# Rework of the waits ahead of the GpSimd selects and of the Vector engine's score merge, probability normalisation and layer-norm statistics

A Trainium2 kernel in raw Bass, reviewed for correctness before it was run.

## The reference

~~~python
import numpy as np
import jax
import jax.numpy as jnp
def _softmax(x, axis=-1):
    return jax.nn.softmax(x, axis=axis)
def _gelu(x):
    return jax.nn.gelu(x, approximate=True)
def _silu(x):
    return jax.nn.silu(x)
def _sigmoid(x):
    return jax.nn.sigmoid(x)
def _layernorm(x, axis=-1, eps=1e-05):
    m = jnp.mean(x, axis=axis, keepdims=True)
    v = jnp.var(x, axis=axis, keepdims=True)
    return (x - m) / jnp.sqrt(v + eps)
def _scatter_add(tgt, idx, src, axis=0):
    return tgt.at[idx].add(src)
def _segment_sum(src, seg, n):
    return jax.ops.segment_sum(src, seg, n)
kernel_name = 'mk_seq_preln_d1_jaxref_r4_b99a35'
def setup_inputs(seed: int=0):
    np.random.seed(seed)
    _w = jnp.asarray
    def _L0_attn_setup():
        import jax, jax.numpy as jnp
        import numpy as np
        DIM, H, KV, HD, WIN = (256, 16, 4, 64, 128)
        EPS = 1e-06
        def rmsnorm(x, w, eps=EPS):
            return x * jax.lax.rsqrt(jnp.mean(x * x, axis=-1, keepdims=True) + eps) * w
        key = jax.random.key(seed)
        ks = jax.random.split(key, 7)
        B, T = (4, 512)
        s = 0.02
        return {'x': jax.random.normal(ks[0], (B, T, DIM), dtype=jnp.float32), 'wq': jax.random.normal(ks[1], (H * HD, DIM), dtype=jnp.float32) * s, 'wk': jax.random.normal(ks[2], (KV * HD, DIM), dtype=jnp.float32) * s, 'wv': jax.random.normal(ks[3], (KV * HD, DIM), dtype=jnp.float32) * s, 'wo': jax.random.normal(ks[4], (DIM, H * HD), dtype=jnp.float32) * s, 'q_norm_w': jnp.ones((HD,), dtype=jnp.float32), 'k_norm_w': jnp.ones((HD,), dtype=jnp.float32)}
    _L0_attn_in = _L0_attn_setup()
    def _L0_ffn_setup():
        import jax, jax.numpy as jnp
        import numpy as np
        key = jax.random.key(seed)
        ks = jax.random.split(key, 5)
        B, S, D_in, D_out, E, R = (4, 256, 256, 256, 8, 16)
        x = jax.random.normal(ks[0], (B, S, D_in), dtype=jnp.float32)
        weight = jax.random.normal(ks[1], (D_out, D_in), dtype=jnp.float32) / np.sqrt(D_in)
        gate_w = jax.random.normal(ks[2], (E, D_in), dtype=jnp.float32) / np.sqrt(D_in)
        lora_U = jax.random.normal(ks[3], (E, R, D_in), dtype=jnp.float32) / np.sqrt(D_in)
        lora_V = jax.random.normal(ks[4], (E, D_out, R), dtype=jnp.float32) / np.sqrt(R)
        return {'x': x, 'weight': weight, 'gate_w': gate_w, 'lora_U': lora_U, 'lora_V': lora_V}
    _L0_ffn_in = _L0_ffn_setup()
    _d = {'L0_attn_x': _L0_attn_in['x'], 'L0_attn_wq': _L0_attn_in['wq'], 'L0_attn_wk': _L0_attn_in['wk'], 'L0_attn_wv': _L0_attn_in['wv'], 'L0_attn_wo': _L0_attn_in['wo'], 'L0_attn_q_norm_w': _L0_attn_in['q_norm_w'], 'L0_attn_k_norm_w': _L0_attn_in['k_norm_w'], 'L0_ffn_weight': _L0_ffn_in['weight'], 'L0_ffn_gate_w': _L0_ffn_in['gate_w'], 'L0_ffn_lora_U': _L0_ffn_in['lora_U'], 'L0_ffn_lora_V': _L0_ffn_in['lora_V']}
    _x0 = _d['L0_attn_x']
    _d['L0_attn_x'] = jax.random.normal(jax.random.fold_in(jax.random.key(seed), 1), (32, 512, 256), dtype=_x0.dtype)
    del _x0
    return _d
def reference(L0_attn_x, L0_attn_wq, L0_attn_wk, L0_attn_wv, L0_attn_wo, L0_attn_q_norm_w, L0_attn_k_norm_w, L0_ffn_weight, L0_ffn_gate_w, L0_ffn_lora_U, L0_ffn_lora_V):
    def _L0_attn_ref(x, wq, wk, wv, wo, q_norm_w, k_norm_w):
        import jax, jax.numpy as jnp
        import numpy as np
        DIM, H, KV, HD, WIN = (256, 16, 4, 64, 128)
        EPS = 1e-06
        def rmsnorm(x, w, eps=EPS):
            return x * jax.lax.rsqrt(jnp.mean(x * x, axis=-1, keepdims=True) + eps) * w
        B, T, D = x.shape
        rep = H // KV
        q = (x @ wq.T).reshape(B, T, H, HD)
        k = (x @ wk.T).reshape(B, T, KV, HD)
        v = (x @ wv.T).reshape(B, T, KV, HD)
        q = rmsnorm(q, q_norm_w)
        k = rmsnorm(k, k_norm_w)
        k = jnp.repeat(k, rep, axis=2)
        v = jnp.repeat(v, rep, axis=2)
        scores = jnp.einsum('bqhd,bkhd->bhqk', q, k) / jnp.sqrt(jnp.float32(HD))
        i = jnp.arange(T)[:, None]
        j = jnp.arange(T)[None, :]
        mask = (i >= j) & (i - j < WIN)
        scores = jnp.where(mask, scores, -jnp.inf)
        attn = jax.nn.softmax(scores, axis=-1)
        y = jnp.einsum('bhqk,bkhd->bqhd', attn, v).reshape(B, T, H * HD)
        return y @ wo.T
    def _L0_ffn_ref(x, weight, gate_w, lora_U, lora_V):
        import jax, jax.numpy as jnp
        import numpy as np
        scaling = 1.0 / lora_U.shape[1]
        B, S, D_in = x.shape
        xt = x.reshape(-1, D_in)
        gate = jax.nn.softmax(xt @ gate_w.T, axis=-1)
        base = xt @ weight.T
        t = jnp.einsum('nh,erh->ner', xt, lora_U)
        lora = jnp.einsum('ne,eor,ner->no', gate, lora_V, t)
        out = base + scaling * lora
        return out.reshape(B, S, -1)
    x = L0_attn_x
    x = x + _L0_attn_ref(_layernorm(x, axis=-1), L0_attn_wq, L0_attn_wk, L0_attn_wv, L0_attn_wo, L0_attn_q_norm_w, L0_attn_k_norm_w)
    x = x + _L0_ffn_ref(_layernorm(x, axis=-1), L0_ffn_weight, L0_ffn_gate_w, L0_ffn_lora_U, L0_ffn_lora_V)
    return x
_drawn_inputs = setup_inputs
def setup_inputs(seed=0):
    import zlib
    import numpy as np
    out = dict(_drawn_inputs(seed))
    spreads = {'L0_attn_q_norm_w': (1.0, 0.6), 'L0_attn_k_norm_w': (1.0, 0.6)}
    factors = {'L0_ffn_gate_w': 3.823}
    for name, (base, spread) in spreads.items():
        noise = np.random.default_rng([zlib.crc32(name.encode()), seed]).standard_normal(out[name].shape)
        drawn = base * np.exp(spread * noise) if base else spread * noise
        out[name] = jnp.asarray(drawn.astype(out[name].dtype))
    for name, factor in factors.items():
        out[name] = (out[name] * factor).astype(out[name].dtype)
    return out
~~~

## The kernel before

This version passed the check below.

~~~python
import concourse.bass as bass
from concourse import mybir
from contextlib import ExitStack
F32 = mybir.dt.float32
F32R = mybir.dt.float32r
I32 = mybir.dt.int32
ALU = mybir.AluOpType
ACT = mybir.ActivationFunctionType
AX = mybir.AxisListType
P = 128
SEQS, SEQ_LEN, DIM = 32, 512, 256
HEADS, KV_HEADS, HD = 16, 4, 64
REP = HEADS // KV_HEADS
QDIM, KVDIM = HEADS * HD, KV_HEADS * HD
EXPERTS, RANK = 8, 16
ER = EXPERTS * RANK
FFN_OUT = DIM + ER + EXPERTS
KC = DIM // P
YC = QDIM // P
TPS = SEQ_LEN // P
TILES = SEQS * TPS
BANK = 512
LN_EPS, RMS_EPS = 1e-5, 1e-6
MASKED = -1e30
CONSTANTS = 7
class Tile:
    def __init__(self, j, k):
        self.j, self.k = j, k
    def __add__(self, d):
        return Tile(self.j, self.k + d)
    def __sub__(self, d):
        return Tile(self.j, self.k - d)
    @property
    def live(self):
        return not isinstance(self.j, int) or 0 <= TPS * self.j + self.k < TILES
    @property
    def slot(self):
        return self.k % TPS
    @property
    def par(self):
        return self.k % 2
    def count(self, per=1, more=0):
        return self.j * (TPS * per) + (self.k * per + more)
    def turn(self, ring):
        return self.j * (TPS // ring) + (self.k // ring + 1)
class Group:
    def __init__(self, tile, g):
        self.tile, self.g = tile + g // KV_HEADS, g % KV_HEADS
    @property
    def live(self):
        return self.tile.live
    @property
    def par(self):
        return self.g % 2
    def done(self, before=0):
        return self.tile.count(KV_HEADS, self.g + 1 - before)
    def prev_done(self):
        n, k = KV_HEADS * (TPS - 1), self.tile.k
        return self.tile.j * n + (k // TPS * n + (KV_HEADS * (k % TPS - 1) + self.g + 1 if k % TPS else 0))
def wait(eng, sem, value):
    if not isinstance(value, int) or value > 0:
        eng.wait_ge(sem, value)
def steps(eng, step):
    for T in range(-2, 1):
        step(Tile(0, T))
    with eng.Fori(0, TILES // TPS - 1) as j:
        for k in range(1, TPS + 1):
            step(Tile(j, k))
    for T in range(TILES - TPS + 1, TILES + 1):
        step(Tile(0, T))
def layer(nc, x, w_qkv, w_o, w_ffn, w_v, norm_w, out):
    ctx = ExitStack()
    with ctx:
        def sb(name, shape, dt=F32):
            return ctx.enter_context(nc.sbuf_tensor(name, shape, dt))
        def sem(name):
            return ctx.enter_context(nc.semaphore(name))
        wqkv_h, wqkv_l = (sb(f"wqkv_{n}", [P, KC, QDIM + 2 * KVDIM], F32R) for n in "hl")
        wo_h, wo_l = (sb(f"wo_{n}", [P, YC, DIM], F32R) for n in "hl")
        wffn_h, wffn_l = (sb(f"wffn_{n}", [P, KC, FFN_OUT], F32R) for n in "hl")
        wv_h, wv_l = (sb(f"wv_{n}", [P, 1, DIM], F32R) for n in "hl")
        w_plain = sb("w_plain", [P, KC * (QDIM + 2 * KVDIM)])
        nw = sb("nw", [P, 2])
        qk_w = sb("qk_w", [P, 1])
        ident, ident_r = sb("ident", [P, P]), sb("ident_r", [P, P], F32R)
        later_key = sb("later_key", [P, P])
        neg_later = sb("neg_later", [P, P])
        minus_half = sb("minus_half", [P, HEADS])
        xs = sb("xs", [P, TPS, DIM])
        x_stats, x_mv, x_ve, x_rstd = sb("x_stats", [P, 6]), sb("x_mv", [P, 2]), sb("x_ve", [P, 1]), sb("x_rstd", [P, 1])
        xn = sb("xn", [P, DIM])
        xT_h, xT_l = sb("xT_h", [P, KC, P], F32R), sb("xT_l", [P, KC, P], F32R)
        k_sq, k_ms, k_ve, k_r = sb("k_sq", [P, KVDIM]), sb("k_ms", [P, KV_HEADS]), sb("k_ve", [P, KV_HEADS]), sb("k_r", [P, KV_HEADS])
        q_sq = [sb(f"q_sq{n}", [P, BANK]) for n in range(2)]
        q_ms, q_ve, q_r = sb("q_ms", [P, HEADS]), sb("q_ve", [P, HEADS]), sb("q_r", [P, HEADS])
        k_nn = sb("k_nn", [P, KV_HEADS, 2, HD])
        q_n = sb("q_n", [P, HEADS, HD])
        q_hl = sb("q_hl", [P, HEADS, 2, HD], F32R)
        qT = sb("qT", [P, 2, HEADS, P], F32R)
        kT_h, kT_l = (sb(n, [P, KV_HEADS, (TPS + 1) * P], F32R) for n in ("kT_h", "kT_l"))
        vz_h, vz_l = (sb(n, [P, TPS, KV_HEADS, 3 * HD], F32R) for n in ("vz_h", "vz_l"))
        merged = sb("merged", [P, 2, REP, P])
        neg_max, den, rden = sb("neg_max", [P, 2, REP]), sb("den", [P, 2, REP]), sb("rden", [P, 2, REP])
        probs = sb("probs", [P, 2, REP, P])
        pT = sb("pT", [P, 2, 2, REP, P], F32R)
        pT_own, pT_prev = (sb(n, [P, 2, 2, REP, P], F32R) for n in ("pT_own", "pT_prev"))
        yT_h, yT_l = sb("yT_h", [P, YC, P], F32R), sb("yT_l", [P, YC, P], F32R)
        x1, hn = sb("x1", [P, DIM]), sb("hn", [P, DIM])
        h_stats, h_mv, h_ve, h_rstd = sb("h_stats", [P, 6]), sb("h_mv", [P, 2]), sb("h_ve", [P, 1]), sb("h_rstd", [P, 1])
        hT_h, hT_l = sb("hT_h", [P, KC, P], F32R), sb("hT_l", [P, KC, P], F32R)
        g_negmax, g_exp, g_den, g_rden, gate = sb("g_negmax", [P, 1]), sb("g_exp", [P, EXPERTS]), sb("g_den", [P, 1]), sb("g_rden", [P, 1]), sb("gate", [P, EXPERTS])
        tg = sb("tg", [P, EXPERTS, RANK])
        tgT_h, tgT_l = sb("tgT_h", [P, P], F32R), sb("tgT_l", [P, P], F32R)
        ob = sb("ob", [P, 2, DIM])
        ps_scores = ctx.enter_context(nc.psum_tensor("ps_scores", [P, REP, 2 * P], F32))
        ps_pT = ctx.enter_context(nc.psum_tensor("ps_pT", [P, REP, P], F32))
        ps_y = ctx.enter_context(nc.psum_tensor("ps_y", [P, BANK], F32))
        ps_post = ctx.enter_context(nc.psum_tensor("ps_post", [P, BANK], F32))
        ps_a, ps_b, ps_c = (ctx.enter_context(nc.psum_tensor(f"ps_{n}", [P, BANK], F32)) for n in "abc")
        s_w, s_nwl = sem("weights_loaded"), sem("norm_weights_loaded")
        s_wh, s_wl, s_const, s_ident_r, s_zero, s_nw = (sem(n) for n in ("weights_high", "weights_low", "constants_set", "ident_r_set", "zeros_set", "norm_product_set"))
        s_x = [sem(f"x_loaded{n}") for n in range(TPS)]
        s_xst, s_xmv, s_xve, s_xrstd, s_xn, s_xt, s_xth, s_xtl = (sem(n) for n in ("x_stats_done", "x_mean_done", "x_var_done", "x_rstd_done", "x_normed", "x_transposed", "xT_high", "xT_low"))
        s_kv, s_q = sem("kv_projected"), [sem(f"q{n}_projected") for n in range(2)]
        s_ksq, s_kms, s_kve, s_kr, s_kn = (sem(n) for n in ("k_squared", "k_summed", "k_mean_square", "k_rms_done", "k_normed"))
        s_vh, s_vl = sem("v_high"), sem("v_low")
        s_qsq, s_qms, s_qve, s_qr, s_qn, s_qh, s_ql = ([sem(f"q{n}_{what}") for n in range(2)] for what in ("squared", "summed", "mean_square", "rms_done", "normed", "high", "low"))
        s_kt, s_kth, s_ktl = sem("k_transposed"), sem("kT_high"), sem("kT_low")
        s_qt, s_qT = sem("q_transposed"), sem("qT_stored")
        s_s, s_own, s_merged, s_max, s_exp, s_rden, s_pn = (sem(n) for n in ("scores_done", "own_scores_copied", "scores_merged", "max_done", "exp_done", "rden_done", "probs_normed"))
        s_pt, s_ph, s_pl, s_po, s_pp, s_pv, s_yh, s_yl = (sem(n) for n in ("probs_transposed", "pT_high", "pT_low", "pT_own_done", "pT_prev_done", "pv_done", "yT_high", "yT_low"))
        s_o, s_x1, s_hst, s_hmv, s_hve, s_hrstd, s_hn, s_ht, s_hth, s_htl = (sem(n) for n in ("o_projected", "x1_done", "h_stats_done", "h_mean_done", "h_var_done", "h_rstd_done", "h_normed", "h_transposed", "hT_high", "hT_low"))
        s_ffn, s_gmax, s_gexp, s_grd, s_gate, s_tg, s_tt, s_tth, s_ttl, s_lv = (sem(n) for n in ("ffn_projected", "gate_max_done", "gate_exp_done", "gate_rden_done", "gate_done", "t_gated", "t_transposed", "tgT_high", "tgT_low", "lora_added"))
        s_ob = sem("out_ready")
        s_st = [sem(f"out_stored{n}") for n in range(2)]
        block = ctx.enter_context(nc.Block())
        WEIGHTS = [(w_qkv, wqkv_h, wqkv_l), (w_ffn, wffn_h, wffn_l), (w_o, wo_h, wo_l), (w_v, wv_h, wv_l)]
        def plain(h):
            _, c, n = h.shape
            return w_plain[:, 0:c * n].rearrange("p (c n) -> p c n", c=c)
        def constant_wait(eng):
            eng.wait_ge(s_const, CONSTANTS)
        @block.sync
        def _(sp):
            def load_x(tile):
                sp.dma_start(xs[:, tile.slot, :], x[bass.ds(tile.count(P), P), :]).then_inc(s_x[tile.slot], 16)
            load_x(Tile(0, 0))
            sp.dma_start(nw[:], norm_w).then_inc(s_nwl, 16)
            for n, (w, h, _low) in enumerate(WEIGHTS):
                if n:
                    sp.wait_ge(s_wl, n)
                sp.dma_start(plain(h), w.rearrange("(c p) n -> p c n", p=P)).then_inc(s_w, 16)
            load_x(Tile(0, 1))
            load_x(Tile(0, 2))
            def step(T):
                if (T + 3).live and T.k >= 0:
                    wait(sp, s_x1, T.count())
                    load_x(T + 3)
                if (T - 1).live:
                    sp.wait_ge(s_ob, T.count())
                    sp.dma_start(out[bass.ds((T - 1).count(P), P), :], ob[:, (T - 1).par, :]).then_inc(s_st[(T - 1).par], 16)
            steps(sp, step)
            for n in range(2):
                sp.wait_ge(s_st[n], 16 * (TILES // 2))
        @block.gpsimd
        def _(pool):
            pool.memset(ident[:], 0.0).then_inc(s_const, 1)
            pool.memset(later_key[:], 0.0).then_inc(s_const, 1)
            pool.memset(neg_later[:], 0.0).then_inc(s_const, 1)
            pool.memset(minus_half[:], -0.5).then_inc(s_const, 1)
            pool.wait_ge(s_const, 4)
            pool.affine_select(out=ident[:], in_=ident[:], compare_op=ALU.not_equal, fill=1.0, base=0,
                               pattern=[[-1, P]], channel_multiplier=1).then_inc(s_const, 1)
            for m, fill in ((later_key, 1.0), (neg_later, MASKED)):
                pool.affine_select(out=m[:], in_=m[:], compare_op=ALU.is_ge, fill=fill, base=0,
                                   pattern=[[-1, P]], channel_multiplier=1).then_inc(s_const, 1)
            def split_probs(G):
                if not G.live:
                    return
                b = G.par
                src = pT[:, b].bitcast(F32).rearrange("p a h q -> p (a h) q")
                constant_wait(pool)
                wait(pool, s_pl, G.done())
                wait(pool, s_pv, G.done(2))
                pool.affine_select(out=pT_own[:, b].rearrange("p a h q -> p (a h) q"), in_=src, compare_op=ALU.is_ge,
                                   fill=0.0, base=0, pattern=[[0, 2 * REP], [1, P]], channel_multiplier=-1).then_inc(s_po, 1)
                if G.tile.slot:
                    pool.affine_select(out=pT_prev[:, b].rearrange("p a h q -> p (a h) q"), in_=src, compare_op=ALU.is_gt,
                                       fill=0.0, base=0, pattern=[[0, 2 * REP], [-1, P]], channel_multiplier=1).then_inc(s_pp, 1)
            def power(tile, ready, out_, in_, done):
                if tile.live:
                    pool.wait_ge(ready, (tile + 1).count())
                    n = in_.shape[-1]
                    pool.tensor_tensor(out_, in_, minus_half[:, 0:n], ALU.pow).then_inc(done, 1)
            def step(T):
                split_probs(Group(T, 0))
                power(T + 1, s_qve[1], q_r[:, 8:16], q_ve[:, 8:16], s_qr[1])
                split_probs(Group(T, 1))
                power(T - 1, s_hve, h_rstd[:], h_ve[:], s_hrstd)
                power(T + 2, s_xve, x_rstd[:], x_ve[:], s_xrstd)
                split_probs(Group(T, 2))
                split_probs(Group(T, 3))
                power(T + 2, s_kve, k_r[:], k_ve[:], s_kr)
                power(T + 2, s_qve[0], q_r[:, 0:8], q_ve[:, 0:8], s_qr[0])
            steps(pool, step)
        @block.scalar
        def _(act):
            for n, (_w, h, _low) in enumerate(WEIGHTS):
                act.wait_ge(s_w, 16 * (n + 1))
                nc.scalar.activation(h[:], plain(h), ACT.Copy).then_inc(s_wh, 1)
            def high_probs(G):
                if G.live:
                    act.wait_ge(s_pt, G.done())
                    wait(act, s_po, G.done(2))
                    wait(act, s_pp, Group(G.tile, G.g - 2).prev_done())
                    nc.scalar.activation(pT[:, G.par, 0], ps_pT[:], ACT.Copy).then_inc(s_ph, 1)
            def exps(G):
                if G.live:
                    act.wait_ge(s_max, G.done())
                    wait(act, s_pt, G.done(2))
                    for h in range(REP):
                        last = nc.scalar.activation(probs[:, G.par, h], merged[:, G.par, h], ACT.Exp,
                                                    bias=neg_max[:, G.par, h:h + 1], accum_out=den[:, G.par, h:h + 1])
                    last.then_inc(s_exp, 1)
            def own_scores(G):
                if G.live and G.tile.slot:
                    act.wait_ge(s_s, G.done())
                    wait(act, s_exp, G.done(2))
                    nc.scalar.activation(merged[:, G.par], ps_scores[:, :, P:2 * P], ACT.Copy).then_inc(s_own, 1)
            def high_y(G):
                if G.live:
                    act.wait_ge(s_pv, G.done())
                    nc.scalar.activation(yT_h[:, 2 * G.g:2 * G.g + 2], ps_y[:, 0:2 * P].rearrange("p (c q) -> p c q", c=2), ACT.Copy).then_inc(s_yh, 1)
            def square_q(tile, n, ps):
                if tile.live:
                    act.wait_ge(s_q[n], (tile + 1).count())
                    nc.scalar.activation(q_sq[n][:], ps[:], ACT.Square).then_inc(s_qsq[n], 1)
            def store_qT(tile, n, ps):
                if tile.live:
                    act.wait_ge(s_qt, tile.count(4, n + 1))
                    nc.scalar.activation(qT[:, tile.par, 4 * n:4 * n + 4], ps[:].rearrange("p (h q) -> p h q", h=4), ACT.Copy).then_inc(s_qT, 1)
            def high_T(tile, ready, out_, ps, n, done):
                if tile.live:
                    act.wait_ge(ready, (tile + 1).count())
                    nc.scalar.activation(out_, ps[:, 0:n], ACT.Copy).then_inc(done, 1)
            def step(T):
                high_probs(Group(T, 0))
                exps(Group(T, 1))
                own_scores(Group(T, 2))
                square_q(T + 1, 1, ps_b)
                high_y(Group(T - 1, 3))
                high_probs(Group(T, 1))
                exps(Group(T, 2))
                own_scores(Group(T, 3))
                if (T + 1).live:
                    act.wait_ge(s_kt, (T + 2).count())
                    if T.k == -1:
                        act.wait_ge(s_nw, 1)
                    c = ((T + 1).slot + 1) * P
                    nc.scalar.activation(kT_h[:, :, c:c + P], ps_c[:].rearrange("p (g k) -> p g k", g=KV_HEADS), ACT.Copy,
                                         scale=qk_w[:, 0:1]).then_inc(s_kth, 1)
                store_qT(T + 1, 0, ps_a)
                store_qT(T + 1, 1, ps_b)
                high_y(Group(T, 0))
                high_probs(Group(T, 2))
                exps(Group(T, 3))
                own_scores(Group(T + 1, 0))
                store_qT(T + 1, 2, ps_a)
                store_qT(T + 1, 3, ps_b)
                high_T(T - 1, s_ht, hT_h[:].rearrange("p c q -> p (c q)"), ps_c, DIM, s_hth)
                high_T(T + 2, s_xt, xT_h[:].rearrange("p c q -> p (c q)"), ps_c, DIM, s_xth)
                high_y(Group(T, 1))
                high_probs(Group(T, 3))
                exps(Group(T + 1, 0))
                own_scores(Group(T + 1, 1))
                if (T - 1).live:
                    act.wait_ge(s_gmax, T.count())
                    nc.scalar.activation(g_exp[:], ps_post[:, DIM + ER:FFN_OUT], ACT.Exp, bias=g_negmax[:, 0:1],
                                         accum_out=g_den[:, 0:1]).then_inc(s_gexp, 1)
                high_T(T - 1, s_tt, tgT_h[:], ps_b, P, s_tth)
                if (T + 2).live:
                    act.wait_ge(s_kv, (T + 3).count())
                    nc.scalar.activation(k_sq[:], ps_c[:, 0:KVDIM], ACT.Square).then_inc(s_ksq, 1)
                    if T.k == -2:
                        act.wait_ge(s_zero, 1)
                    nc.scalar.activation(vz_h[:, (T + 2).slot, :, HD:2 * HD], ps_c[:, KVDIM:].rearrange("p (g d) -> p g d", g=KV_HEADS),
                                         ACT.Copy).then_inc(s_vh, 1)
                square_q(T + 2, 0, ps_a)
                high_y(Group(T, 2))
            steps(act, step)
        @block.vector
        def _(dve):
            dve.wait_ge(s_const, CONSTANTS)
            nc.vector.tensor_copy(ident_r[:], ident[:]).then_inc(s_ident_r, 1)
            for m in (vz_h, vz_l):
                for s in range(TPS):
                    last = nc.vector.memset(m[:, s].bitcast(F32), 0.0)
            for m in (kT_h, kT_l):
                last = nc.vector.memset(m[:, :, 0:P].bitcast(F32), 0.0)
            last.then_inc(s_zero, 1)
            dve.wait_ge(s_nwl, 16)
            nc.vector.tensor_scalar(qk_w[:], nw[:, 0:1], nw[:, 1:2], float(HD) ** -0.5, ALU.mult, ALU.mult).then_inc(s_nw, 1)
            for n, (_w, h, low) in enumerate(WEIGHTS):
                dve.wait_ge(s_wh, n + 1)
                nc.vector.tensor_tensor(low[:], plain(h), h[:].bitcast(F32), ALU.subtract).then_inc(s_wl, 1)
            def stats(tile, src, st, mv, ve, s_st_, s_mv_, s_ve_):
                n = (tile + 1).count()
                nc.vector.bn_stats(st[:], src).then_inc(s_st_, 1)
                constant_wait(dve)
                dve.wait_ge(s_st_, n)
                nc.vector.bn_aggr(mv[:], st[:]).then_inc(s_mv_, 1)
                dve.wait_ge(s_mv_, n)
                nc.vector.tensor_scalar_add(ve[:], mv[:, 1:2], LN_EPS).then_inc(s_ve_, 1)
            def low_probs(G):
                if G.live:
                    dve.wait_ge(s_ph, G.done())
                    nc.vector.tensor_tensor(pT[:, G.par, 1], ps_pT[:], pT[:, G.par, 0].bitcast(F32), ALU.subtract).then_inc(s_pl, 1)
            def merge(G):
                if not G.live:
                    return
                m = merged[:, G.par]
                every = [P, REP, P]
                if G.tile.slot:
                    constant_wait(dve)
                    dve.wait_ge(s_own, G.prev_done())
                    nc.vector.copy_predicated(m, later_key[:].bitcast(I32).unsqueeze(1).to_broadcast(every),
                                              ps_scores[:, :, 0:P]).then_inc(s_merged, 1)
                else:
                    dve.wait_ge(s_s, G.done())
                    wait(dve, s_exp, G.done(2))
                    nc.vector.tensor_tensor(m, ps_scores[:, :, P:2 * P], neg_later[:].unsqueeze(1).to_broadcast(every),
                                            ALU.add).then_inc(s_merged, 1)
                dve.wait_ge(s_merged, G.done())
                nc.vector.tensor_reduce(neg_max[:, G.par], m, AX.X, ALU.max, negate=True).then_inc(s_max, 1)
            def norm_probs(G):
                if G.live:
                    dve.wait_ge(s_exp, G.done())
                    nc.vector.reciprocal(rden[:, G.par], den[:, G.par]).then_inc(s_rden, 1)
                    dve.wait_ge(s_rden, G.done())
                    nc.vector.tensor_tensor(probs[:, G.par], probs[:, G.par], rden[:, G.par].unsqueeze(2).to_broadcast([P, REP, P]),
                                            ALU.mult).then_inc(s_pn, 1)
            def low_y(G):
                if G.live:
                    dve.wait_ge(s_yh, G.done())
                    c = slice(2 * G.g, 2 * G.g + 2)
                    nc.vector.tensor_tensor(yT_l[:, c], ps_y[:, 0:2 * P].rearrange("p (c q) -> p c q", c=2), yT_h[:, c].bitcast(F32),
                                            ALU.subtract).then_inc(s_yl, 1)
            def mean_square(tile, sq, ms, ve, ready, s1, s2):
                if tile.live:
                    n = (tile + 1).count()
                    dve.wait_ge(ready, n)
                    nc.vector.reduce_sum(ms, sq.rearrange("p (h d) -> p h d", d=HD), AX.X).then_inc(s1, 1)
                    dve.wait_ge(s1, n)
                    nc.vector.tensor_scalar(ve, ms, 1.0 / HD, RMS_EPS, ALU.mult, ALU.add).then_inc(s2, 1)
            def norm_q(tile, n, ps):
                if not tile.live:
                    return
                c, every = slice(8 * n, 8 * n + 8), [P, 8, HD]
                done = (tile + 1).count()
                dve.wait_ge(s_qr[n], done)
                nc.vector.tensor_tensor(q_n[:, c], ps[:].rearrange("p (h d) -> p h d", d=HD), q_r[:, c].unsqueeze(2).to_broadcast(every),
                                        ALU.mult).then_inc(s_qn[n], 1)
                dve.wait_ge(s_qn[n], done)
                wait(dve, s_qt, tile.count(4, 2 * n + 2 - 4))
                nc.vector.tensor_copy(q_hl[:, c, 0], q_n[:, c]).then_inc(s_qh[n], 1)
                dve.wait_ge(s_qh[n], done)
                nc.vector.tensor_tensor(q_hl[:, c, 1], q_n[:, c], q_hl[:, c, 0].bitcast(F32), ALU.subtract).then_inc(s_ql[n], 1)
            def low_T(tile, ready, out_, ps, n, hi, done):
                if tile.live:
                    dve.wait_ge(ready, (tile + 1).count())
                    nc.vector.tensor_tensor(out_, ps[:, 0:n], hi.bitcast(F32), ALU.subtract).then_inc(done, 1)
            def flat(a):
                return a[:].rearrange("p c q -> p (c q)")
            def step(T):
                low_probs(Group(T, 0))
                merge(Group(T, 2))
                norm_probs(Group(T, 1))
                norm_q(T + 1, 0, ps_a)
                mean_square(T + 1, q_sq[1][:], q_ms[:, 8:16], q_ve[:, 8:16], s_qsq[1], s_qms[1], s_qve[1])
                low_y(Group(T - 1, 3))
                low_probs(Group(T, 1))
                merge(Group(T, 3))
                norm_probs(Group(T, 2))
                if (T - 1).live:
                    dve.wait_ge(s_o, T.count())
                    nc.vector.tensor_tensor(x1[:], ps_post[:, 0:DIM], xs[:, (T - 1).slot], ALU.add).then_inc(s_x1, 1)
                    dve.wait_ge(s_x1, T.count())
                    stats(T - 1, x1[:], h_stats, h_mv, h_ve, s_hst, s_hmv, s_hve)
                norm_q(T + 1, 1, ps_b)
                if (T + 2).live:
                    dve.wait_ge(s_x[(T + 2).slot], (T + 2).turn(TPS) * 16)
                    stats(T + 2, xs[:, (T + 2).slot], x_stats, x_mv, x_ve, s_xst, s_xmv, s_xve)
                if (T + 1).live:
                    dve.wait_ge(s_kth, (T + 2).count())
                    c = ((T + 1).slot + 1) * P
                    nc.vector.scalar_tensor_tensor(kT_l[:, :, c:c + P], ps_c[:].rearrange("p (g k) -> p g k", g=KV_HEADS), qk_w[:, 0:1],
                                                   kT_h[:, :, c:c + P].bitcast(F32), op0=ALU.mult, op1=ALU.subtract).then_inc(s_ktl, 1)
                if (T - 1).live:
                    dve.wait_ge(s_hrstd, T.count())
                    nc.vector.tensor_scalar(hn[:], x1[:], h_mv[:, 0:1], h_rstd[:, 0:1], ALU.subtract, ALU.mult).then_inc(s_hn, 1)
                low_y(Group(T, 0))
                low_probs(Group(T, 2))
                if (T + 2).live:
                    dve.wait_ge(s_xrstd, (T + 3).count())
                    nc.vector.tensor_scalar(xn[:], xs[:, (T + 2).slot], x_mv[:, 0:1], x_rstd[:, 0:1], ALU.subtract, ALU.mult).then_inc(s_xn, 1)
                merge(Group(T + 1, 0))
                norm_probs(Group(T, 3))
                low_T(T - 1, s_hth, flat(hT_l), ps_c, DIM, flat(hT_h), s_htl)
                low_T(T + 2, s_xth, flat(xT_l), ps_c, DIM, flat(xT_h), s_xtl)
                low_y(Group(T, 1))
                low_probs(Group(T, 3))
                merge(Group(T + 1, 1))
                if (T - 1).live:
                    dve.wait_ge(s_ffn, T.count())
                    nc.vector.tensor_reduce(g_negmax[:], ps_post[:, DIM + ER:FFN_OUT], AX.X, ALU.max, negate=True).then_inc(s_gmax, 1)
                norm_probs(Group(T + 1, 0))
                if (T - 1).live:
                    dve.wait_ge(s_gexp, T.count())
                    nc.vector.reciprocal(g_rden[:], g_den[:]).then_inc(s_grd, 1)
                    dve.wait_ge(s_grd, T.count())
                    nc.vector.tensor_scalar(gate[:], g_exp[:], g_rden[:, 0:1], 1.0 / RANK, ALU.mult, ALU.mult).then_inc(s_gate, 1)
                    dve.wait_ge(s_gate, T.count())
                    nc.vector.tensor_tensor(tg[:], ps_post[:, DIM:DIM + ER].rearrange("p (e r) -> p e r", e=EXPERTS),
                                            gate[:].unsqueeze(2).to_broadcast([P, EXPERTS, RANK]), ALU.mult).then_inc(s_tg, 1)
                mean_square(T + 2, k_sq[:], k_ms[:], k_ve[:], s_ksq, s_kms, s_kve)
                low_T(T - 1, s_tth, tgT_l[:], ps_b, P, tgT_h[:], s_ttl)
                if (T + 2).live:
                    dve.wait_ge(s_vh, (T + 3).count())
                    s = (T + 2).slot
                    nc.vector.tensor_tensor(vz_l[:, s, :, HD:2 * HD], ps_c[:, KVDIM:].rearrange("p (g d) -> p g d", g=KV_HEADS),
                                            vz_h[:, s, :, HD:2 * HD].bitcast(F32), ALU.subtract).then_inc(s_vl, 1)
                    dve.wait_ge(s_kr, (T + 3).count())
                    wait(dve, s_kt, (T + 2).count())
                    every = [P, KV_HEADS, 2, HD]
                    nc.vector.tensor_tensor(k_nn[:], ps_c[:, 0:KVDIM].rearrange("p (g d) -> p g d", g=KV_HEADS).unsqueeze(2).to_broadcast(every),
                                            k_r[:].unsqueeze(2).unsqueeze(3).to_broadcast(every), ALU.mult).then_inc(s_kn, 1)
                mean_square(T + 2, q_sq[0][:], q_ms[:, 0:8], q_ve[:, 0:8], s_qsq[0], s_qms[0], s_qve[0])
                if (T - 1).live:
                    dve.wait_ge(s_lv, T.count())
                    wait(dve, s_st[(T - 1).par], (T - 1).turn(2) * 16 - 16)
                    nc.vector.tensor_tensor(ob[:, (T - 1).par], ps_post[:, 0:DIM], x1[:], ALU.add).then_inc(s_ob, 1)
                low_y(Group(T, 2))
            steps(dve, step)
        @block.tensor
        def _(pe):
            def three(ps, stat_h, stat_l, mov_h, mov_l, first, last, onto_ended=False):
                nc.tensor.matmul(ps, stat_h, mov_h, start=first, stop=False, skip_group_check=onto_ended)
                nc.tensor.matmul(ps, stat_l, mov_h, start=False, stop=False, skip_group_check=onto_ended)
                return nc.tensor.matmul(ps, stat_h, mov_l, start=False, stop=last, skip_group_check=onto_ended)
            def transpose_probs(G):
                if G.live:
                    pe.wait_ge(s_pn, G.done())
                    wait(pe, s_pl, G.done(1))
                    for h in range(REP):
                        last = nc.tensor.transpose(ps_pT[:, h], probs[:, G.par, h], ident[:])
                    last.then_inc(s_pt, 1)
            def scores(G):
                if not G.live:
                    return
                T, g = G.tile, G.g
                pe.wait_ge(s_qT, T.count(4, g + 1))
                if g == 0:
                    pe.wait_ge(s_ktl, (T + 1).count())
                wait(pe, s_merged, G.done(1))
                keys = slice(T.slot * P, (T.slot + 2) * P)
                for h in range(REP):
                    q = qT[:, T.par, REP * g + h]
                    nc.tensor.matmul(ps_scores[:, h], q, kT_h[:, g, keys], start=True, stop=False)
                    last = nc.tensor.matmul(ps_scores[:, h], q, kT_l[:, g, keys], start=False, stop=True)
                last.then_inc(s_s, 1)
            def attend(G):
                if not G.live:
                    return
                T, g = G.tile, G.g
                wait(pe, s_yl, G.done(1))
                blocks = [(T.slot, pT_own)] + ([(T.slot - 1, pT_prev)] if T.slot else [])
                pe.wait_ge(s_po, G.done())
                if g == 0:
                    pe.wait_ge(s_vl, (T + 1).count())
                n = 0
                for s, pt in blocks:
                    if n:
                        pe.wait_ge(s_pp, G.prev_done())
                    for half in range(2):
                        cols = slice(HD - HD * half, HD - HD * half + P)
                        vh, vl = vz_h[:, s, g, cols], vz_l[:, s, g, cols]
                        ph, pl = (pt[:, G.par, m, 2 * half:2 * half + 2] for m in range(2))
                        for v, p in ((vh, ph), (vl, ph), (vh, pl)):
                            last = nc.tensor.matmul(ps_y[:, 0:2 * P], v, p, start=n == 0, stop=n == 6 * len(blocks) - 1)
                            n += 1
                last.then_inc(s_pv, 1)
            def project(tile, ps, cols, done):
                for c in range(KC):
                    last = three(ps[:, 0:cols.stop - cols.start], xT_h[:, c], xT_l[:, c], wqkv_h[:, c, cols], wqkv_l[:, c, cols], c == 0, c == KC - 1)
                last.then_inc(done, 1)
            def out_project(tile, chunks):
                for c in chunks:
                    last = three(ps_post[:, 0:DIM], yT_h[:, c], yT_l[:, c], wo_h[:, c], wo_l[:, c], c == 0, c == YC - 1)
                return last
            def transpose_q(tile, n, ps):
                if tile.live:
                    for h in range(4):
                        last = nc.tensor.transpose(ps[:, h * P:(h + 1) * P].bitcast(F32R), q_hl[:, 4 * n + h].rearrange("p a d -> p (a d)"), ident_r[:])
                    last.then_inc(s_qt, 1)
            pe.wait_ge(s_const, CONSTANTS)
            pe.wait_ge(s_ident_r, 1)
            pe.wait_ge(s_zero, 1)
            pe.wait_ge(s_wl, 1)
            def step(T):
                transpose_probs(Group(T, 0))
                scores(Group(T, 2))
                if (T - 1).live:
                    pe.wait_ge(s_yl, T.count(4, -1))
                    wait(pe, s_ob, (T - 1).count())
                    out_project(T - 1, range(0, YC - 2))
                if (T + 1).live:
                    wait(pe, s_ttl, (T - 1).count())
                    project(T + 1, ps_b, slice(BANK, 2 * BANK), s_q[1])
                attend(Group(T - 1, 3))
                transpose_probs(Group(T, 1))
                scores(Group(T, 3))
                if (T + 1).live:
                    pe.wait_ge(s_kn, (T + 2).count())
                    pe.wait_ge(s_vl, (T + 2).count())
                    for g in range(KV_HEADS):
                        last = nc.tensor.transpose(ps_c[:, g * P:(g + 1) * P], k_nn[:, g].rearrange("p a d -> p (a d)"), ident[:])
                    last.then_inc(s_kt, 1)
                if (T - 1).live:
                    pe.wait_ge(s_yl, T.count(4))
                    out_project(T - 1, range(YC - 2, YC)).then_inc(s_o, 1)
                if (T + 1).live:
                    pe.wait_ge(s_ql[0], (T + 2).count())
                    transpose_q(T + 1, 0, ps_a)
                    pe.wait_ge(s_ql[1], (T + 2).count())
                    transpose_q(T + 1, 1, ps_b)
                attend(Group(T, 0))
                transpose_probs(Group(T, 2))
                scores(Group(T + 1, 0))
                if (T + 1).live:
                    pe.wait_ge(s_qT, (T + 1).count(4, 1))
                    transpose_q(T + 1, 2, ps_a)
                    pe.wait_ge(s_qT, (T + 1).count(4, 2))
                    transpose_q(T + 1, 3, ps_b)
                if (T - 1).live:
                    pe.wait_ge(s_hn, T.count())
                    wait(pe, s_ktl, min_count(T + 2))
                    for c in range(KC):
                        last = nc.tensor.transpose(ps_c[:, c * P:(c + 1) * P], hn[:, c * P:(c + 1) * P], ident[:])
                    last.then_inc(s_ht, 1)
                if (T + 2).live:
                    pe.wait_ge(s_xn, (T + 3).count())
                    wait(pe, s_ktl, (T + 2).count())
                    wait(pe, s_htl, T.count())
                    for c in range(KC):
                        last = nc.tensor.transpose(ps_c[:, c * P:(c + 1) * P], xn[:, c * P:(c + 1) * P], ident[:])
                    last.then_inc(s_xt, 1)
                if (T - 1).live:
                    pe.wait_ge(s_htl, T.count())
                    for c in range(KC):
                        last = three(ps_post[:, 0:FFN_OUT], hT_h[:, c], hT_l[:, c], wffn_h[:, c], wffn_l[:, c], c == 0, c == KC - 1)
                    last.then_inc(s_ffn, 1)
                attend(Group(T, 1))
                transpose_probs(Group(T, 3))
                scores(Group(T + 1, 1))
                if (T + 2).live:
                    pe.wait_ge(s_xtl, (T + 3).count())
                    project(T + 2, ps_c, slice(QDIM, QDIM + 2 * KVDIM), s_kv)
                if (T - 1).live:
                    pe.wait_ge(s_tg, T.count())
                    wait(pe, s_qT, min_count(T + 2, 4))
                    nc.tensor.transpose(ps_b[:, 0:P], tg[:].rearrange("p e r -> p (e r)"), ident[:]).then_inc(s_tt, 1)
                if (T + 2).live:
                    wait(pe, s_qT, (T + 1).count(4, 3))
                    project(T + 2, ps_a, slice(0, BANK), s_q[0])
                if (T - 1).live:
                    pe.wait_ge(s_ttl, T.count())
                    three(ps_post[:, 0:DIM], tgT_h[:], tgT_l[:], wv_h[:, 0], wv_l[:, 0], False, True, onto_ended=True).then_inc(s_lv, 1)
                attend(Group(T, 2))
                if T.k == -2:
                    pe.wait_ge(s_wl, len(WEIGHTS))
            steps(pe, step)
def min_count(tile, per=1):
    n = tile.count(per)
    return min(n, TILES * per) if isinstance(n, int) else n
def kernel(L0_attn_x, L0_attn_wq, L0_attn_wk, L0_attn_wv, L0_attn_wo, L0_attn_q_norm_w, L0_attn_k_norm_w,
           L0_ffn_weight, L0_ffn_gate_w, L0_ffn_lora_U, L0_ffn_lora_V):
    import numpy as np
    import concourse.bacc as bacc
    from concourse.bass_utils import run_bass_kernel_spmd
    as_np = np.asarray
    wo = as_np(L0_attn_wo).T.reshape(KV_HEADS, 2, 2, HD, DIM).transpose(0, 2, 1, 3, 4).reshape(QDIM, DIM)
    norm = np.stack([as_np(L0_attn_q_norm_w), as_np(L0_attn_k_norm_w)], axis=1)
    arrays = {
        "x": as_np(L0_attn_x).reshape(SEQS * SEQ_LEN, DIM),
        "w_qkv": np.concatenate([as_np(L0_attn_wq), as_np(L0_attn_wk), as_np(L0_attn_wv)], axis=0).T,
        "w_o": wo,
        "w_ffn": np.concatenate([as_np(L0_ffn_weight), as_np(L0_ffn_lora_U).reshape(ER, DIM), as_np(L0_ffn_gate_w)], axis=0).T,
        "w_v": as_np(L0_ffn_lora_V).transpose(0, 2, 1).reshape(ER, DIM),
        "norm_w": np.concatenate([norm, norm], axis=0),
    }
    arrays = {n: np.ascontiguousarray(a) for n, a in arrays.items()}
    nc = bacc.Bacc("TRN2", target_bir_lowering=False, num_devices=1)
    args = [nc.dram_tensor(n, a.shape, F32, kind="ExternalInput").ap() for n, a in arrays.items()]
    out = nc.dram_tensor("out", [SEQS * SEQ_LEN, DIM], F32, kind="ExternalOutput").ap()
    layer(nc, *args, out)
    r = run_bass_kernel_spmd(nc, [arrays], core_ids=[0])
    return r.results[0]["out"].reshape(SEQS, SEQ_LEN, DIM)
~~~

## The change

The change removes the repeated waits on the constants semaphore from the per-tile path. Loop-valued waits now sit on ordinary instructions that do useful work, or on a tiny spare multiply on GpSimd, ahead of `affine_select`, `copy_predicated` and `bn_aggr`. On the Vector engine, the merge of a new group is interleaved with the normalisation of the previous one, and `bn_stats` is separated from `bn_aggr` by independent work. Results and semaphore counts should stay the same, with fewer stalls.

~~~diff
--- before.py
+++ after.py
@@ -85,8 +85,9 @@
         ident, ident_r = sb("ident", [P, P]), sb("ident_r", [P, P], F32R)
         later_key = sb("later_key", [P, P])
         neg_later = sb("neg_later", [P, P])
         minus_half = sb("minus_half", [P, HEADS])
+        pool_spare = sb("pool_spare", [P, 1])
         xs = sb("xs", [P, TPS, DIM])
         x_stats, x_mv, x_ve, x_rstd = sb("x_stats", [P, 6]), sb("x_mv", [P, 2]), sb("x_ve", [P, 1]), sb("x_rstd", [P, 1])
         xn = sb("xn", [P, DIM])
         xT_h, xT_l = sb("xT_h", [P, KC, P], F32R), sb("xT_l", [P, KC, P], F32R)
@@ -137,10 +138,8 @@
         WEIGHTS = [(w_qkv, wqkv_h, wqkv_l), (w_ffn, wffn_h, wffn_l), (w_o, wo_h, wo_l), (w_v, wv_h, wv_l)]
         def plain(h):
             _, c, n = h.shape
             return w_plain[:, 0:c * n].rearrange("p (c n) -> p c n", c=c)
-        def constant_wait(eng):
-            eng.wait_ge(s_const, CONSTANTS)
         @block.sync
         def _(sp):
             def load_x(tile):
                 sp.dma_start(xs[:, tile.slot, :], x[bass.ds(tile.count(P), P), :]).then_inc(s_x[tile.slot], 16)
@@ -178,11 +177,11 @@
                 if not G.live:
                     return
                 b = G.par
                 src = pT[:, b].bitcast(F32).rearrange("p a h q -> p (a h) q")
-                constant_wait(pool)
                 wait(pool, s_pl, G.done())
                 wait(pool, s_pv, G.done(2))
+                pool.tensor_tensor(pool_spare[:], minus_half[:, 0:1], minus_half[:, 0:1], ALU.mult)
                 pool.affine_select(out=pT_own[:, b].rearrange("p a h q -> p (a h) q"), in_=src, compare_op=ALU.is_ge,
                                    fill=0.0, base=0, pattern=[[0, 2 * REP], [1, P]], channel_multiplier=-1).then_inc(s_po, 1)
                 if G.tile.slot:
                     pool.affine_select(out=pT_prev[:, b].rearrange("p a h q -> p (a h) q"), in_=src, compare_op=ALU.is_gt,
@@ -302,43 +301,41 @@
             nc.vector.tensor_scalar(qk_w[:], nw[:, 0:1], nw[:, 1:2], float(HD) ** -0.5, ALU.mult, ALU.mult).then_inc(s_nw, 1)
             for n, (_w, h, low) in enumerate(WEIGHTS):
                 dve.wait_ge(s_wh, n + 1)
                 nc.vector.tensor_tensor(low[:], plain(h), h[:].bitcast(F32), ALU.subtract).then_inc(s_wl, 1)
-            def stats(tile, src, st, mv, ve, s_st_, s_mv_, s_ve_):
+            def mean_and_var(tile, st, mv, ve, s_st_, s_mv_, s_ve_):
                 n = (tile + 1).count()
-                nc.vector.bn_stats(st[:], src).then_inc(s_st_, 1)
-                constant_wait(dve)
-                dve.wait_ge(s_st_, n)
+                if isinstance(n, int):
+                    dve.wait_ge(s_st_, n)
                 nc.vector.bn_aggr(mv[:], st[:]).then_inc(s_mv_, 1)
                 dve.wait_ge(s_mv_, n)
                 nc.vector.tensor_scalar_add(ve[:], mv[:, 1:2], LN_EPS).then_inc(s_ve_, 1)
             def low_probs(G):
                 if G.live:
                     dve.wait_ge(s_ph, G.done())
                     nc.vector.tensor_tensor(pT[:, G.par, 1], ps_pT[:], pT[:, G.par, 0].bitcast(F32), ALU.subtract).then_inc(s_pl, 1)
-            def merge(G):
-                if not G.live:
-                    return
-                m = merged[:, G.par]
-                every = [P, REP, P]
-                if G.tile.slot:
-                    constant_wait(dve)
-                    dve.wait_ge(s_own, G.prev_done())
-                    nc.vector.copy_predicated(m, later_key[:].bitcast(I32).unsqueeze(1).to_broadcast(every),
-                                              ps_scores[:, :, 0:P]).then_inc(s_merged, 1)
-                else:
-                    dve.wait_ge(s_s, G.done())
-                    wait(dve, s_exp, G.done(2))
-                    nc.vector.tensor_tensor(m, ps_scores[:, :, P:2 * P], neg_later[:].unsqueeze(1).to_broadcast(every),
-                                            ALU.add).then_inc(s_merged, 1)
-                dve.wait_ge(s_merged, G.done())
-                nc.vector.tensor_reduce(neg_max[:, G.par], m, AX.X, ALU.max, negate=True).then_inc(s_max, 1)
-            def norm_probs(G):
-                if G.live:
-                    dve.wait_ge(s_exp, G.done())
-                    nc.vector.reciprocal(rden[:, G.par], den[:, G.par]).then_inc(s_rden, 1)
-                    dve.wait_ge(s_rden, G.done())
-                    nc.vector.tensor_tensor(probs[:, G.par], probs[:, G.par], rden[:, G.par].unsqueeze(2).to_broadcast([P, REP, P]),
+            def merge_and_norm(new, old):
+                if new.live and new.tile.slot:
+                    dve.wait_ge(s_own, new.prev_done())
+                if old.live:
+                    dve.wait_ge(s_exp, old.done())
+                    nc.vector.reciprocal(rden[:, old.par], den[:, old.par]).then_inc(s_rden, 1)
+                if new.live:
+                    m = merged[:, new.par]
+                    every = [P, REP, P]
+                    if new.tile.slot:
+                        nc.vector.copy_predicated(m, later_key[:].bitcast(I32).unsqueeze(1).to_broadcast(every),
+                                                  ps_scores[:, :, 0:P]).then_inc(s_merged, 1)
+                    else:
+                        dve.wait_ge(s_s, new.done())
+                        wait(dve, s_exp, new.done(2))
+                        nc.vector.tensor_tensor(m, ps_scores[:, :, P:2 * P], neg_later[:].unsqueeze(1).to_broadcast(every),
+                                                ALU.add).then_inc(s_merged, 1)
+                    dve.wait_ge(s_merged, new.done())
+                    nc.vector.tensor_reduce(neg_max[:, new.par], m, AX.X, ALU.max, negate=True).then_inc(s_max, 1)
+                if old.live:
+                    dve.wait_ge(s_rden, old.done())
+                    nc.vector.tensor_tensor(probs[:, old.par], probs[:, old.par], rden[:, old.par].unsqueeze(2).to_broadcast([P, REP, P]),
                                             ALU.mult).then_inc(s_pn, 1)
             def low_y(G):
                 if G.live:
                     dve.wait_ge(s_yh, G.done())
@@ -372,49 +369,51 @@
             def flat(a):
                 return a[:].rearrange("p c q -> p (c q)")
             def step(T):
                 low_probs(Group(T, 0))
-                merge(Group(T, 2))
-                norm_probs(Group(T, 1))
+                merge_and_norm(Group(T, 2), Group(T, 1))
                 norm_q(T + 1, 0, ps_a)
                 mean_square(T + 1, q_sq[1][:], q_ms[:, 8:16], q_ve[:, 8:16], s_qsq[1], s_qms[1], s_qve[1])
                 low_y(Group(T - 1, 3))
                 low_probs(Group(T, 1))
-                merge(Group(T, 3))
-                norm_probs(Group(T, 2))
+                merge_and_norm(Group(T, 3), Group(T, 2))
                 if (T - 1).live:
                     dve.wait_ge(s_o, T.count())
                     nc.vector.tensor_tensor(x1[:], ps_post[:, 0:DIM], xs[:, (T - 1).slot], ALU.add).then_inc(s_x1, 1)
                     dve.wait_ge(s_x1, T.count())
-                    stats(T - 1, x1[:], h_stats, h_mv, h_ve, s_hst, s_hmv, s_hve)
+                    nc.vector.bn_stats(h_stats[:], x1[:]).then_inc(s_hst, 1)
+                    dve.wait_ge(s_hst, T.count())
                 norm_q(T + 1, 1, ps_b)
+                if (T - 1).live:
+                    mean_and_var(T - 1, h_stats, h_mv, h_ve, s_hst, s_hmv, s_hve)
                 if (T + 2).live:
                     dve.wait_ge(s_x[(T + 2).slot], (T + 2).turn(TPS) * 16)
-                    stats(T + 2, xs[:, (T + 2).slot], x_stats, x_mv, x_ve, s_xst, s_xmv, s_xve)
+                    nc.vector.bn_stats(x_stats[:], xs[:, (T + 2).slot]).then_inc(s_xst, 1)
+                    dve.wait_ge(s_xst, (T + 3).count())
                 if (T + 1).live:
                     dve.wait_ge(s_kth, (T + 2).count())
                     c = ((T + 1).slot + 1) * P
                     nc.vector.scalar_tensor_tensor(kT_l[:, :, c:c + P], ps_c[:].rearrange("p (g k) -> p g k", g=KV_HEADS), qk_w[:, 0:1],
                                                    kT_h[:, :, c:c + P].bitcast(F32), op0=ALU.mult, op1=ALU.subtract).then_inc(s_ktl, 1)
+                if (T + 2).live:
+                    mean_and_var(T + 2, x_stats, x_mv, x_ve, s_xst, s_xmv, s_xve)
                 if (T - 1).live:
                     dve.wait_ge(s_hrstd, T.count())
                     nc.vector.tensor_scalar(hn[:], x1[:], h_mv[:, 0:1], h_rstd[:, 0:1], ALU.subtract, ALU.mult).then_inc(s_hn, 1)
                 low_y(Group(T, 0))
                 low_probs(Group(T, 2))
                 if (T + 2).live:
                     dve.wait_ge(s_xrstd, (T + 3).count())
                     nc.vector.tensor_scalar(xn[:], xs[:, (T + 2).slot], x_mv[:, 0:1], x_rstd[:, 0:1], ALU.subtract, ALU.mult).then_inc(s_xn, 1)
-                merge(Group(T + 1, 0))
-                norm_probs(Group(T, 3))
+                merge_and_norm(Group(T + 1, 0), Group(T, 3))
                 low_T(T - 1, s_hth, flat(hT_l), ps_c, DIM, flat(hT_h), s_htl)
                 low_T(T + 2, s_xth, flat(xT_l), ps_c, DIM, flat(xT_h), s_xtl)
                 low_y(Group(T, 1))
                 low_probs(Group(T, 3))
-                merge(Group(T + 1, 1))
+                merge_and_norm(Group(T + 1, 1), Group(T + 1, 0))
                 if (T - 1).live:
                     dve.wait_ge(s_ffn, T.count())
                     nc.vector.tensor_reduce(g_negmax[:], ps_post[:, DIM + ER:FFN_OUT], AX.X, ALU.max, negate=True).then_inc(s_gmax, 1)
-                norm_probs(Group(T + 1, 0))
                 if (T - 1).live:
                     dve.wait_ge(s_gexp, T.count())
                     nc.vector.reciprocal(g_rden[:], g_den[:]).then_inc(s_grd, 1)
                     dve.wait_ge(s_grd, T.count())
~~~

## The check

The check is the build for the chip, then a run in the instruction-level simulator with its race detector on. The run must end, and the outputs must be finite and agree with the reference within bounds. The ways it can end:

A. it passes
B. a data race: two accesses to the same memory (SBUF, PSUM or DRAM) that nothing orders, a PSUM bank conflict among them
C. a semaphore race: a wait that different increments can meet, or an increment or clear that is not ordered with a wait and can change what the wait sees
D. deadlock or hang: instructions wait on each other for ever, whether the build finds the cycle, the simulator stops, or the run times out
E. NaN or inf turns up in an output or on the way
F. wrong values: finite, but they differ from the reference by more than the check allows
G. a read of memory that was never written or still holds another tile's data, or an access out of bounds
H. the build refuses the kernel: no space, an operand or instruction that the hardware rules do not allow, or a check of the builder such as low-precision accumulation
I. the chip stops the program with an error

## The review, before the run

**Removed constant waits.** After Pool's own setup selects, `later_key` and `neg_later` are read only by the Vector engine, which still begins with `dve.wait_ge(s_const, CONSTANTS)`. PE keeps its own wait. `split_probs` reads `pT` and now `minus_half`. The `minus_half` memset is one of the four covered by `pool.wait_ge(s_const, 4)`. No call to `constant_wait`, `merge`, `norm_probs` or `stats` remains.

**GpSimd selects.** The `s_pl` and `s_pv` waits now precede the spare multiply, and the `affine_select` follows it in the same queue. So `pT` is still read after `low_probs(G)`, and `pT_own`/`pT_prev` are still overwritten only after `attend(G-2)`.

**`pool_spare`: the place that deserves the least trust.** Every group writes the same [P,1] column, and the multiply has no increment of its own.
- From (T,1) to (T,2) the writes are ordered by `s_hrstd` and `s_xrstd`, because DVE waits for both before a later `s_pl`.
- From (T,2) to (T,3) no semaphore orders them. `s_pl(T,3)` needs only `s_po(T,1)` through `high_probs`, and the `s_pv` wait reaches only (T,1). The pair (T,0) to (T,1) is the same.
- What remains is program order on one engine: same partitions, hence the same Q7 core, and nobody reads the value. This is write after write, not the read-after-write case that needs a semaphore.
- A detector that demands a semaphore even here would report it. No pair in the old code settles the question, apart from PE accumulation in PSUM.

**`merge_and_norm`, data.** `s_own(new)` is waited for before the reciprocal, so `copy_predicated` still follows it in the queue. `rden[old.par]` was last read by the multiply of old-2. That reaches this point through `s_pn`, `s_pt`, the ACT wait in `exps`, and `s_exp(old)`. The multiply still waits for `s_rden`, and the reduce for `s_merged`. Each semaphore gets one increment per group, as before.

**`merge_and_norm`, cycles.** `s_max(new)` now depends on `s_exp(old)`, so the engine orders matter.
- ACT runs `exps(T,1)` before `own_scores(T,2)`, `exps(T,2)` before `own_scores(T,3)`, and `exps(T,3)` before `own_scores(T+1,0)`.
- `exps(T+1,0)` comes before both `own_scores(T+1,1)` and the `s_gmax` wait, so moving that normalisation ahead of `g_negmax` closes no loop.
- In each case `exps(old)` needs `s_max(old)`, from an earlier merge, and `s_pt(old-2)`, whose `s_pn` is already given.
- The slot-0 branch waits for `s_s(new)`. PE needs only `s_merged(new-1)` and the q/k data for it.
- In the prologue at T=-1, the pair (0,0) has no live old group. The pair (0,1)/(0,0) waits for an `exps(0,0)` whose maximum has been computed.

**Statistics.** The self-wait `dve.wait_ge(s_hst, T.count())` stays between `bn_stats` and `bn_aggr`, and likewise for `s_xst` at `(T + 3).count()`. In the loop only the second copy of the wait is dropped, since `n` is not an int there. `norm_q(T+1,1)` needs `s_qr[1]`, which GpSimd gives before its `s_hve` wait. The `kT_l` step needs `s_kth`, which depends on neither `s_xve` nor `s_hve`. `h_mv` and `x_mv` are still overwritten after their readers, through `s_hth` and `s_xth`.

**Build.** In the loop every tile is live, so a reciprocal always precedes `copy_predicated`, and `norm_q` or the `kT_l` operation precedes `bn_aggr`. Tail steps use integer waits. GpSimd `tensor_tensor` already takes loop-valued waits in `power`. SBUF use is roughly 201 KB per partition of about 213 KB, so four more bytes fit. PSUM stays at eight banks with its accesses in the same order.

**Numerics.** Every formula is unchanged, and the spare product is a finite 0.25.

The reorder closes cleanly. The remaining doubt is the unsignalled spare write, which an in-order engine makes harmless.

Chances: A 59%, B 28%, C 1%, D 4%, E 1%, F 1%, G 1%, H 4%, I 1%.
Forecast: A

## The result

The version failed with a data race.

~~~text
RaceCondition: Single-core race (core 0)
WRITE(pool_spare) without proper synchronization with prior op WRITE(pool_spare) which is Pool instruction #20, but this WRITE is only synchronized with Pool instructions through #19.
Prior Instruction I-186 :  PL TensorTensor wait:S[pT_low]>=1 out=[dt.float32@pool_spare_set:[[1, 128], [1, 1]]] in=[dt.float32@minus_half_set:[[16, 128], [1, 1]], dt.float32@minus_half_set:[[16, 128], [1, 1]]] op=AluOpType.mult 
Current Instruction I-191 :  PL TensorTensor wait:S[pT_low]>=2 out=[dt.float32@pool_spare_set:[[1, 128], [1, 1]]] in=[dt.float32@minus_half_set:[[16, 128], [1, 1]], dt.float32@minus_half_set:[[16, 128], [1, 1]]] op=AluOpType.mult 
~~~

## The repair

A later version passed the same check. Against the failing version:

~~~diff
--- before.py
+++ after.py
@@ -86,7 +86,7 @@
         later_key = sb("later_key", [P, P])
         neg_later = sb("neg_later", [P, P])
         minus_half = sb("minus_half", [P, HEADS])
-        pool_spare = sb("pool_spare", [P, 1])
+        pool_spare = sb("pool_spare", [P, KV_HEADS])
         xs = sb("xs", [P, TPS, DIM])
         x_stats, x_mv, x_ve, x_rstd = sb("x_stats", [P, 6]), sb("x_mv", [P, 2]), sb("x_ve", [P, 1]), sb("x_rstd", [P, 1])
         xn = sb("xn", [P, DIM])
@@ -180,7 +180,7 @@
                 src = pT[:, b].bitcast(F32).rearrange("p a h q -> p (a h) q")
                 wait(pool, s_pl, G.done())
                 wait(pool, s_pv, G.done(2))
-                pool.tensor_tensor(pool_spare[:], minus_half[:, 0:1], minus_half[:, 0:1], ALU.mult)
+                pool.tensor_tensor(pool_spare[:, G.g:G.g + 1], minus_half[:, 0:1], minus_half[:, 0:1], ALU.mult)
                 pool.affine_select(out=pT_own[:, b].rearrange("p a h q -> p (a h) q"), in_=src, compare_op=ALU.is_ge,
                                    fill=0.0, base=0, pattern=[[0, 2 * REP], [1, P]], channel_multiplier=-1).then_inc(s_po, 1)
                 if G.tile.slot:
~~~

## Which parts matter

Each of these was run through the same check:

- only the part of the repair at lines 89 to 89 (from `pool_spare = sb("pool_spare", [P, 1])`) of the failing version: was refused by the build ("AssertionError: tensor_tensor free size mismatch: AP[0] has 4 elements per partition, AP[1] has 1 elements per partition /   line 204, in _: steps(pool, step) /   line 65, in steps: step(Tile(0, T))")
- only the part of the repair at lines 183 to 183 (from `pool.tensor_tensor(pool_spare[:], minus_half[:, 0:1], minus_half[:, 0:`) of the failing version: was refused by the build ("IndexError: slice (Some(1), Some(2), None) for dimension 1 is out of range [0, 1] for [128, 1] /   line 204, in _: steps(pool, step) /   line 65, in steps: step(Tile(0, T))")

## Why

**The lines.** `split_probs` gained `pool.tensor_tensor(pool_spare[:], minus_half[:, 0:1], minus_half[:, 0:1], ALU.mult)`. It runs once per group and always writes the same column of `pool_spare = sb("pool_spare", [P, 1])`. It has no `.then_inc`, and the `s_pl` and `s_pv` waits ahead of it are the ones the select already had.

**The pair in the message.** The two instructions wait for `pT_low` (`s_pl`) at 1 and 2. `G.done()` is 1 for `Group(Tile(0, 0), 0)` and 2 for `Group(Tile(0, 0), 1)`. These are the first two spare writes of the run, in `step(Tile(0, 0))`.

**What the second write knows.**
- For group 1, `G.done(2)` is 4·0 + (1 + 1 − 2) = 0, so `wait(pool, s_pv, G.done(2))` emits nothing.
- The remaining wait, `s_pl` at 2, comes from `low_probs(Group(T, 1))` on the Vector engine. Behind it stand `s_ph` from ScalarE, then `s_pt` and `s_pn`.
- In `high_probs` for that group, `wait(act, s_po, G.done(2))` is also zero. On PE, `transpose_probs(Group(T, 1))` comes before `attend(Group(T, 0))`, the first PE wait for `s_po` of group 0.
- The newest Pool result that the Vector engine has waited for is `s_qr[0]` of tile 1, in `norm_q(T + 1, 0, ps_a)`. It comes from the last `power` of `step(Tile(0, -1))`, which stands directly before group 0's spare multiply in Pool's program.

This fits the message: synchronised through #19, with the prior write at #20. The tool's numbering base is not shown, so the identification rests on adjacency and the semaphore values.

By the same reading, (T,2) to (T,3) is unordered on every tile, since no `power` stands between those groups. The tool reported only the first pair.

**The repair.** `pool_spare` gets `KV_HEADS` columns, and group `G.g` writes column `G.g:G.g + 1`. Neighbouring groups no longer touch the same bytes. A column is written again four groups later. By then `wait(pool, s_pv, G.done(2))` has seen `attend` of group G−2. PE waited there for `s_po`, which a select later than the older spare writes had raised. The conflict is therefore removed and the reuse truly ordered, with no new wait.

The two repair lines form one edit. The wider tile alone was refused, with 4 elements against 1; the column slice alone was refused as out of range. Neither run says anything about the race; only the two together were shown to pass.

By the `s_pv` argument, two columns indexed by `G.par` should also be enough (not run).

**What has nothing to do with it.** `merge_and_norm`, `mean_and_var`, the moved `bn_stats` and the removed `constant_wait` all stay unchanged in the later version that passed.

**Not settled.** The passing versions contain PE accumulation into the same PSUM bytes with no semaphore between the matmuls, so that is accepted. Beyond that, the runs are not analysed here for which same-engine pairs the detector accepts on queue order alone. The failing run shows that this Pool write after write is not accepted.

## On a chip

Harm is unlikely: both writes store the same value, 0.25, and no instruction reads `pool_spare`, so their order cannot change an output. That rests on the code. The Trainium skill's "GPSIMD Engine Reference" adds that each core handles its own 16 partitions and starts the next instruction after finishing its share, so the same core makes both writes; no chip run is shown.

## The review in hindsight

The review named `pool_spare` as the place of least trust and gave the failing pair: "The pair (T,0) to (T,1) is the same", meaning that no semaphore orders it. It then forecast A because "an in-order engine makes harmless" the write. That answers whether the chip would be harmed, while the check asks whether anything the detector counts orders the two accesses.

The unchecked assumption was that queue order on Pool counts for the detector. The nearest precedent pointed the other way. `pool.wait_ge(s_const, 4)` stands between Pool's memsets and its own selects, which rewrite `ident`, `later_key` and `neg_later` on the same partitions. That pair also involves a read, and nothing shows that the detector required the wait, so it was a hint and not proof.

One detail was wrong. "DVE waits for both before a later `s_pl`" does not hold for (T,1) to (T,2): the `s_xrstd` wait follows `low_probs(Group(T, 2))`. Only `s_hrstd` orders that pair, and at T = 0 tile −1 is not live, so there is no such wait.

The clearance of the Vector reorder, the cycles and the build held, since the repaired version keeps all of that and passes.

## What to carry to other kernels

When a filler instruction is added to carry a wait, treat its output as a real buffer: find what orders each write with the previous one. On GpSimd the race detector did not accept queue order between two writes of the same bytes, even though nothing reads them. Where an existing wait already reaches back a known number of groups, rotating the output over at least that many slots can remove the conflict without a new wait; check for each reuse of a slot that the wait really covers the filler's last write to it. Keep "harmless on the chip" and "accepted by the race detector" as separate questions.
